# A change to a kernel

A Trainium2 kernel in raw Bass. Each change is traced through the code before it is run; then its result is given, and at the end why.

## The inputs

The reference program's inputs, by name, type and shape:

~~~text
x: float32 [128, 512]
src: int32 [2176]
dst: int32 [2176]
L0_gnn_W: float32 [8, 512, 64]
L0_gnn_a: float32 [8, 128, 1]
L0_ffn_r_w1: float32 [512, 128]
L0_ffn_r_b1: float32 [128]
L0_ffn_r_w2: float32 [128, 3]
L0_ffn_r_b2: float32 [3]
L0_ffn_wq0: float32 [512, 512]
L0_ffn_wk0: float32 [512, 512]
L0_ffn_wv0: float32 [512, 512]
L0_ffn_wo0: float32 [512, 512]
L0_ffn_wq1: float32 [512, 512]
L0_ffn_wk1: float32 [512, 256]
L0_ffn_wv1: float32 [512, 256]
L0_ffn_wo1: float32 [512, 512]
L0_ffn_wq2: float32 [512, 512]
L0_ffn_wk2: float32 [512, 64]
L0_ffn_wv2: float32 [512, 64]
L0_ffn_wo2: float32 [512, 512]
L1_gnn_norm1_g: float32 [512]
L1_gnn_norm1_b: float32 [512]
L1_gnn_norm2_g: float32 [512]
L1_gnn_norm2_b: float32 [512]
L1_gnn_W_conv: float32 [512, 512]
L1_gnn_b_conv: float32 [512]
L1_gnn_Wq: float32 [512, 512]
L1_gnn_Wk: float32 [512, 512]
L1_gnn_Wv: float32 [512, 512]
L1_gnn_Wo: float32 [512, 512]
L1_gnn_proj: float32 [256, 64]
L1_ffn_w_q: float32 [512, 512]
L1_ffn_keys: float32 [8, 256, 2, 32]
L1_ffn_weight_down_embed: float32 [2048, 512]
L1_ffn_weight_up_embed: float32 [2048, 512]
L2_gnn_virt_h: float32 [1, 512]
L2_gnn_virt_edge_index: int32 [2, 1]
L2_gnn_Wq: float32 [512, 512]
L2_gnn_Wk: float32 [512, 512]
L2_gnn_Wv: float32 [512, 512]
L2_gnn_bn_gamma: float32 [512]
L2_gnn_bn_beta: float32 [512]
L2_ffn_gate_Wk: float32 [512, 512]
L2_ffn_gate_bk: float32 [512]
L2_ffn_expert_queries: float32 [8, 512]
L2_ffn_Wqkv: float32 [8, 1536, 512]
L2_ffn_bqkv: float32 [8, 1536]
L2_ffn_Wo: float32 [8, 512, 512]
L2_ffn_bo: float32 [8, 512]
L2_ffn_g1: float32 [8, 512]
L2_ffn_be1: float32 [8, 512]
L2_ffn_W1: float32 [8, 64, 512]
L2_ffn_bf1: float32 [8, 64]
L2_ffn_W2: float32 [8, 512, 64]
L2_ffn_bf2: float32 [8, 512]
L2_ffn_g2: float32 [8, 512]
L2_ffn_be2: float32 [8, 512]
L3_gnn_W1: float32 [512, 512]
L3_gnn_b1: float32 [512]
L3_gnn_W2: float32 [512, 512]
L3_gnn_b2: float32 [512]
L3_gnn_W3: float32 [512, 512]
L3_gnn_b3: float32 [512]
L3_ffn_router_w: float32 [512, 8]
L3_ffn_router_b: float32 [8]
L3_ffn_Wi: float32 [8, 512, 2048]
L3_ffn_Wh: float32 [8, 512, 2048]
L3_ffn_b: float32 [8, 2048]
L3_ffn_Wo: float32 [8, 512, 512]
L3_ffn_bo: float32 [8, 512]
~~~

## The kernel

This version passes the check below. Parts that the changes do not touch are left out, as marked.

~~~python
from contextlib import ExitStack
import concourse.bass as bass
from concourse import mybir
F32 = mybir.dt.float32
BF16 = mybir.dt.bfloat16
I32 = mybir.dt.int32
U32 = mybir.dt.uint32
ALU = mybir.AluOpType
ACT = mybir.ActivationFunctionType
AX = mybir.AxisListType
P = 128
D = 512
CH = D // P
H = 8
DH = D // H
EDGES_PER_PARTITION = 2176 // P
EPS = 1e-5
SUBLAYERS = 8
PERF_N = 64
PERF_M = 256
PERF_EPS = 1e-6
KV_BANKS = (0, 1, 2, 6)
KEYS = 256
TOPK = 16
PICKS = TOPK * TOPK
E = 8
F2 = 64
NEG = -3.0e38
GAT_NEG = -9000000000000000.0
BV, BO, G1, BE1, G2 = range(5)
N1G, N1B, N2G, N2B, BCONV, BNG, BNB, GATEB, GCNB1, GCNB2 = range(10)
DENSE_USED = {
# ... lines 33 to 40 left out
DENSE = list(DENSE_USED)
SLOTS = 6
STEPS = {
# ... lines 44 to 75 left out
STEP_BASE = {}
# ... lines 77 to 81 left out
def build(nc, A, out):
    ctx = ExitStack()
    signals = {}
    def sig(name):
        name = STEP_BASE.get(name, (name, 0))[0]
        if name not in signals:
            signals[name] = ctx.enter_context(nc.semaphore(name))
        return signals[name]
    def at(name, value):
        return sig(name), STEP_BASE.get(name, (name, 0))[1] + value
    with ctx:
        def sb(name, shape, dt=F32):
            return ctx.enter_context(nc.sbuf_tensor(name, shape, dt))
        ps = ctx.enter_context(nc.psum_tensor("ps", [P, 8, 512], F32))
# ... lines 96 to 103 left out
        r_b2 = sb("r_b2", [1, 3])
        attn_a = erows[:, 0, 0:2, :]
        cols = sb("cols", [P, 10, CH])
        proj_t = sb("proj_t", [P, PERF_M])
        keys_t = sb("keys_t", [P, 2, KEYS])
        bqk = sb("bqk", [P, E * 8])
        bf1 = sb("bf1", [F2, E])
        eq_t = sb("eq_t", [P, CH, E])
        be2 = sb("be2", [E, D])
        gcn_b3 = sb("gcn_b3", [P, D])
        router_w = sb("router_w", [P, CH, E])
        router_b = sb("router_b", [P, E])
        lstm_b = sb("lstm_b", [P, E * 16])
        lstm_hb = sb("lstm_hb", [P, E * 16])
        lstm_bo = sb("lstm_bo", [E, D])
        ident = sb("ident", [P, P])
        iota_i = sb("iota_i", [P, P], I32)
        iota_f = sb("iota_f", [P, P])
        minus_half = sb("minus_half", [P, CH])
        ones = sb("ones", [P, P])
        src_i = sb("src_i", [P, EDGES_PER_PARTITION], I32)
        dst_i = sb("dst_i", [P, EDGES_PER_PARTITION], I32)
        src_f = sb("src_f", [P, EDGES_PER_PARTITION])
        dst_f = sb("dst_f", [P, EDGES_PER_PARTITION])
        one_hot = ew[:, 1, 0:EDGES_PER_PARTITION * P].bitcast(BF16).rearrange("p (a t n) -> p a t n", a=2, n=P)
        cnt_sd = sb("cnt_sd", [P, P])
        gat_cap = sb("gat_cap", [P, P])
        mean_sd = sb("mean_sd", [P, P])
        gcn_sd = sb("gcn_sd", [P, P])
        mean_ds = sb("mean_ds", [P, P])
        gcn_ds = sb("gcn_ds", [P, P])
        mean_col = sb("mean_col", [P, 1])
        deg_col = sb("deg_col", [P, 1])
        dis_col = sb("dis_col", [P, 1])
        x = sb("x", [P, D])
        y = sb("y", [P, D])
        y_t = sb("y_t", [P, CH, P])
        z_t = sb("z_t", [P, CH, P])
        acc = sb("acc", [P, D])
        qk_t = sb("qk_t", [P, 2 * CH, P])
        v = sb("v", [P, H * (DH + 1)])
        prob_store = sb("prob_store", [P, 4 * 4 * (DH + 1)])
        prob = prob_store[:, 0:H * P].rearrange("p (h n) -> p h n", h=H)
        prob_t = sb("prob_t", [P, H, P])
        ctxv = sb("ctxv", [P, D])
        ctx_t = sb("ctx_t", [P, CH, P])
        t1 = sb("t1", [P, D])
        x1 = sb("x1", [P, D])
        x1_t = sb("x1_t", [P, CH, P])
        h1_t = sb("h1_t", [F2 + 1, P])
        h2 = sb("h2", [P, D])
        big = sb("big", [P, 2 * H * P])
        ln_st = sb("ln_st", [P, 6])
        half_st = sb("half_st", [P, 2, 6])
        ln_mv = sb("ln_mv", [P, 2])
        ln_var = sb("ln_var", [P, 1])
        ln_rstd = sb("ln_rstd", [P, 1])
        bn_st = sb("bn_st", [P, CH, 6])
        bn_mv = sb("bn_mv", [P, CH, 2])
        bn_var = sb("bn_var", [P, CH])
        bn_rstd = sb("bn_rstd", [P, CH])
        bn_scale = sb("bn_scale", [P, CH])
        bn_shift = sb("bn_shift", [P, CH])
        nmax = sb("nmax", [P, H])
        nmax_s = sb("nmax_s", [P, H])
        rsum = sb("rsum", [P, H])
        rinv = sb("rinv", [P, H])
        s_cat = sb("s_cat", [P, 40])
        gat_l = sb("gat_l", [40, P])
        gat_r = sb("gat_r", [40, H, P])
        r_mean = sb("r_mean", [P, CH])
        r_hcol = sb("r_hcol", [P, 1])
        r_p = sb("r_p", [1, 8])
        r_top = sb("r_top", [1, 8])
        selected = sb("selected", [1, 8], U32)
        small = sb("small", [P, 32])
        perf_r = sb("perf_r", [4, 2, PERF_N])
        perf_k2 = sb("perf_k2", [4, 2])
        topv = sb("topv", [P, 4, TOPK])
        topi = sb("topi", [P, 4, TOPK], U32)
        topif = sb("topif", [P, 4, TOPK])
        best = sb("best", [P, 4, TOPK])
        negbest = sb("negbest", [P, 4])
        picksum = sb("picksum", [P, H])
        pickinv = sb("pickinv", [P, H])
        gate8 = sb("gate8", [P, E])
        gated = sb("gated", [P, E])
        gidx = sb("gidx", [P, 8], U32)
        gidxf = sb("gidxf", [P, 8])
        gtop = sb("gtop", [P, 8])
        gated_t = sb("gated_t", [E, P])
        rg = sb("rg", [P, 1])
        def l2_wqk(u):
            return ew[:, u, 0:2 * CH * D].rearrange("p (c n) -> p c n", c=CH)
        def l2_wv(u):
            return ew[:, u, 2 * CH * D:3 * CH * D].rearrange("p (c n) -> p c n", c=CH)
        def wo_of(u):
            return ew[:, u, 3 * CH * D:4 * CH * D].rearrange("p (c n) -> p c n", c=CH)
        def l3_wi(u):
            return ew[:, u, 0:CH * D].rearrange("p (c n) -> p c n", c=CH)
        def l3_wgo(u):
            return ew[:, u, CH * D:3 * CH * D].rearrange("p (c n) -> p c n", c=CH)
        landed, so_far = {}, [0] * SLOTS
        for n, name in enumerate(DENSE):
            so_far[n % SLOTS] += 32 if name == "peer_tables" else 16
            landed[name] = so_far[n % SLOTS]
        def slot(name):
            return dense[:, DENSE.index(name) % SLOTS, :]
        def matrix(name, n=D):
            return slot(name)[:, 0:CH * n].rearrange("p (c n) -> p c n", c=CH)
        peer_down = slot("peer_tables")[:, 0:CH * PICKS].rearrange("p (c n) -> p c n", c=CH)
        peer_up = slot("peer_tables")[:, CH * PICKS:CH * PICKS + 2 * D].rearrange("p (c n) -> p c n", c=2)
        heads_v = v[:, :].rearrange("p (h e) -> p h e", h=H)
        pair_v = v[:, :].rearrange("p (g a e) -> p g a e", g=4, a=2)
        hd = ctxv[:, :].rearrange("p (g a d) -> p g a d", g=4, a=2)
        peer_work, peer_work2 = (tile[:, :].rearrange("p (b n) -> p b n", b=2) for tile in (t1, h2))
        wide = big[:, :].rearrange("p (a n) -> p a n", a=2)
        kv_sb = prob_store[:, :].rearrange("p (b n) -> p b n", b=4)
# ... lines 222 to 226 left out
        def bank(b):
            return ps[:, b, :]
        def bank_heads(b):
            return ps[:, b, :].rearrange("p (h d) -> p h d", h=H)
        def ctx_half(copy, a):
            r = slice(DH * a, DH * a + DH)
            pt = ps[r, a, 0:CH * PERF_N].rearrange("p (c n) -> p c n", c=CH)
            copy(x1_t[r, :, 0:PERF_N], pt)
            return copy(x1_t[r, :, PERF_N:P], pt[:, :, PERF_N - 1:PERF_N].broadcast_to([DH, CH, P - PERF_N]))
        def bank_chunks(b):
            return ps[:, b, :].rearrange("p (c n) -> p c n", c=CH)
# ... lines 238 to 251 left out
            def load_l2(e, u):
                sp.dma_start(l2_wqk(u), A["l2_wqk"][e]).then_inc(sig(f"l2_wqk_landed{u}"), 16)
                sp.dma_start(l2_wv(u), A["l2_wv"][e]).then_inc(sig(f"l2_wv_landed{u}"), 16)
                sp.dma_start(wo_of(u), A["l2_wo"][e]).then_inc(sig(f"l2_wo_landed{u}"), 16)
                sp.dma_start(ew1[:, u], A["l2_w1"][e]).then_inc(sig(f"l2_small_landed{u}"), 16)
                sp.dma_start(ew2[:, u], A["l2_w2"][e]).then_inc(sig(f"l2_small_landed{u}"), 16)
            def load_l2_rows(e, u):
                sp.dma_start(erows[:, u], A["l2_rows"][e].rearrange("(a r) n -> a r n", a=1)
                             .broadcast_to([P, 5, D])).then_inc(sig(f"l2_rows_landed{u}"), 16)
            def load_l3(e, u):
                sp.dma_start(l3_wi(u), A["l3_wi"][e][:, :, 0:D]).then_inc(sig(f"l3_wi_landed{u}"), 16)
                sp.dma_start(l3_wgo(u), A["l3_wi"][e][:, :, 2 * D:4 * D]).then_inc(sig(f"l3_wgo_landed{u}"), 16)
                sp.dma_start(wo_of(u), A["l3_wo"][e]).then_inc(sig(f"l3_wo_landed{u}"), 16)
# ... lines 265 to 299 left out
            def reload_wqk(n):
                sp.wait_ge(*at("l2_qk_projected", n * 2 - 2))
                sp.dma_start(l2_wqk(n % 2), A["l2_wqk"][n]).then_inc(sig(f"l2_wqk_landed{n % 2}"), 16)
            def reload_wv(n):
                sp.wait_ge(*at("l2_v_projected", n - 1))
                sp.dma_start(l2_wv(n % 2), A["l2_wv"][n]).then_inc(sig(f"l2_wv_landed{n % 2}"), 16)
            reload_wqk(2)
            reload_wqk(3)
            reload_wv(2)
            for n in range(2, E):
                u = n % 2
                sp.wait_ge(*at("l2_o_projected", n * 2 - 2))
                sp.dma_start(wo_of(u), A["l2_wo"][n]).then_inc(sig(f"l2_wo_landed{u}"), 16)
                if n + 2 < E:
                    reload_wqk(n + 2)
                sp.wait_ge(*at("l2_h2_projected", n - 1))
                sp.dma_start(ew1[:, u], A["l2_w1"][n]).then_inc(sig(f"l2_small_landed{u}"), 16)
                sp.dma_start(ew2[:, u], A["l2_w2"][n]).then_inc(sig(f"l2_small_landed{u}"), 16)
                if n + 1 < E:
                    reload_wv(n + 1)
                sp.wait_ge(*at("l2_expert_added", n - 1))
                load_l2_rows(n, u)
            for u in range(2):
                sp.wait_ge(*at("l2_qk_projected", 2 * (E - 1 + u)))
                sp.wait_ge(*at("l2_v_projected", E - 1 + u))
                sp.wait_ge(*at("l2_o_projected", 2 * (E - 1 + u)))
                load_l3(u, u)
            with sp.Fori(1, E // 2) as i:
                for u in range(2):
                    n = i * 2 + u
                    sp.wait_ge(*at("l3_gates_projected", n * 3 - 3))
                    sp.dma_start(l3_wi(u), A["l3_wi"][n][:, :, 0:D]).then_inc(sig(f"l3_wi_landed{u}"), 16)
                    sp.dma_start(l3_wgo(u), A["l3_wi"][n][:, :, 2 * D:4 * D]).then_inc(sig(f"l3_wgo_landed{u}"), 16)
                    sp.wait_ge(*at("l3_o_projected", n - 1))
                    sp.dma_start(wo_of(u), A["l3_wo"][n]).then_inc(sig(f"l3_wo_landed{u}"), 16)
            for s, value in (("router_landed", 64), ("params_landed", 48), ("late_params_landed", 160)):
                sp.wait_ge(*at(s, value))
            sp.wait_ge(*at("x_updated", SUBLAYERS))
            sp.dma_start(out, acc[:]).then_inc(sig("out_written"), 16)
            sp.wait_ge(*at("out_written", 16))
        @block.gpsimd
        def _(pool):
            pool.memset(ident[:], 0.0).then_inc(sig("pool_cleared"), 1)
            pool.memset(gat_r[:], 0.0).then_inc(sig("pool_cleared"), 1)
            pool.memset(minus_half[:], -0.5).then_inc(sig("const_ready"), 1)
            pool.memset(ones[:], 1.0).then_inc(sig("const_ready"), 1)
            pool.iota(iota_i[:], pattern=[[1, P]], base=0, channel_multiplier=0).then_inc(sig("iota_ready"), 1)
            pool.wait_ge(*at("pool_cleared", 2))
            pool.affine_select(out=ident[:], in_=ident[:], compare_op=ALU.not_equal, fill=1.0, base=0,
                               pattern=[[-1, P]], channel_multiplier=1).then_inc(sig("const_ready"), 1)
            pool.wait_ge(*at("const_ready", 3))
            for p0 in (0, 32):
                if p0:
                    pool.wait_ge(*at("gat_r_ready", 1))
                pool.affine_select(out=gat_r[p0:p0 + H], in_=gat_r[p0:p0 + H], compare_op=ALU.not_equal,
                                   fill=1.0, base=0, pattern=[[-1, H], [0, P]], channel_multiplier=1) \
                    .then_inc(sig("gat_r_ready"), 1)
            pool.wait_ge(*at("gat_r_ready", 2))
            def layer_norm_rstd(k):
                pool.wait_ge(*at("ln_var_ready", k + 1))
                pool.tensor_tensor(ln_rstd[:], ln_var[:], minus_half[:, 0:1], ALU.pow).then_inc(sig("ln_rstd_ready"), 1)
            def batch_norm_rstd(k):
                pool.wait_ge(*at("bn_var_ready", k + 1))
                pool.tensor_tensor(bn_rstd[:], bn_var[:], minus_half[:], ALU.pow).then_inc(sig("bn_rstd_ready"), 1)
            layer_norm_rstd(0)
            layer_norm_rstd(1)
            pool.wait_ge(*at("gcn_deg_ready", 1))
            pool.tensor_tensor(dis_col[:], deg_col[:], minus_half[:, 0:1], ALU.pow).then_inc(sig("gcn_dis_ready"), 1)
            layer_norm_rstd(2)
            batch_norm_rstd(0)
            batch_norm_rstd(1)
            layer_norm_rstd(3)
            def pair_sums(k):
                for h in (2 * k, 2 * k + 1):
                    if h % 2 == 0:
                        pool.wait_ge(*at("peer_top_ready", k + 1))
                    else:
                        pool.wait_ge(*at("peer_sum_ready", h))
                    pool.tensor_tensor(peer_all[:, h % 4, :].rearrange("p (i j) -> p i j", i=TOPK),
                                       topv[:, h % 4, :].unsqueeze(2).broadcast_to([P, TOPK, TOPK]),
                                       topif[:, h % 4, :].unsqueeze(1).broadcast_to([P, TOPK, TOPK]), ALU.add) \
                        .then_inc(sig("peer_sum_ready"), 1)
            def diagonal(k):
                pool.wait_ge(*at("peer_inv_ready", k + 1))
                if k:
                    pool.wait_ge(*at("peer_head_added", 2 * k - 1))
                pool.tensor_scalar(x1_t[:, 0, :], ident[:], pickinv[:, 2 * k:2 * k + 1], None, ALU.mult) \
                    .then_inc(sig("peer_diag_ready0"), 1)
            for k in range(H // 2):
                pair_sums(k)
                if k >= 2:
                    diagonal(k - 2)
            diagonal(H // 2 - 2)
            diagonal(H // 2 - 1)
            layer_norm_rstd(4)
            batch_norm_rstd(2)
            layer_norm_rstd(5)
            def residual_rows(n, rows_value, u):
                pool.wait_ge(*at(f"l2_rows_landed{u}", rows_value))
                pool.tensor_tensor(erows[:, u, BO, :], erows[:, u, BO, :], y[:], ALU.add) \
                    .then_inc(sig("l2_residual_ready"), 1)
            def inner_norms(n, first):
                pool.wait_ge(*at("l2_var_ready", n * 2 + first))
                pool.tensor_tensor(ln_rstd[:], ln_var[:], minus_half[:, 0:1], ALU.pow).then_inc(sig("l2_rstd_ready"), 1)
            pool.wait_ge(*at("y_ready", 12))
            residual_rows(0, 16, 0)
            with pool.Fori(0, E // 2 - 1) as i:
                for u in range(2):
                    inner_norms(i * 2 + u, 1)
                    pool.wait_ge(*at("l2_prob_ready", i * 4 + (2 * u + 4)))
                    residual_rows(i * 2 + u + 1, i * 16 + 16 * (u + 1), 1 - u)
                    inner_norms(i * 2 + u, 2)
            inner_norms(E - 2, 1)
            pool.wait_ge(*at("l2_prob_ready", 2 * E))
            residual_rows(E - 1, 16 * (E // 2), 1)
            inner_norms(E - 2, 2)
            inner_norms(E - 1, 1)
            inner_norms(E - 1, 2)
            layer_norm_rstd(6)
            layer_norm_rstd(7)
        @block.scalar
        def _(act):
            for tile, name in ((src_i[:], "src"), (dst_i[:], "dst")):
                act.dma_start(tile, A[name]).then_inc(sig("edges_landed"), 16)
            act.preload_act_table(ACT.Exp)
            def layer_norm_t(k):
                for half in range(2):
                    act.wait_ge(*at("y_transposed", 2 * k + half + 1))
                    last = nc.scalar.copy(y_t[:, 2 * half:2 * half + 2, :].rearrange("p c n -> p (c n)"),
                                          ps[:, 7 - half, 0:2 * P])
                last.then_inc(sig("y_t_ready"), 1)
            def exps(scores_max, done, n, scale, halves=range(2)):
                for a in halves:
                    act.wait_ge(*at(scores_max, n * 2 + (a + 1)))
                    for g in range(4):
                        s = 4 * a + g
                        last = nc.scalar.activation(prob[:, s, :], ps[:, 3 + a, g * P:(g + 1) * P], ACT.Exp,
                                                    bias=nmax_s[:, s:s + 1], scale=scale, accum_out=rsum[:, s:s + 1])
                    last.then_inc(sig(done), 1)
            layer_norm_t(0)
            act.wait_ge(*at("gat_h_projected", 1))
            act.wait_ge(*at("gat_s_ready", 1))
            nc.scalar.copy(v[:, 0:D], bank(0)).then_inc(sig("gat_h_ready"), 1)
            act.wait_ge(*at("gat_scored", 1))
            for a in range(2):
                nc.scalar.mul(wide[:, a, 0:512], bank(3 + a), 0.2).then_inc(sig("gat_leak_ready"), 1)
            for h in range(H):
                if h % 4 == 0:
                    act.wait_ge(*at("gat_max_ready", h // 4 + 1))
                nc.scalar.activation(prob[:, h, :], prob[:, h, :], ACT.Exp, bias=nmax[:, h:h + 1],
                                     accum_out=rsum[:, h:h + 1]).then_inc(sig("gat_prob_ready"), 1)
            act.wait_ge(*at("gat_prob_transposed", 2))
            nc.scalar.copy(prob_t[:, 4:8, :].rearrange("p h n -> p (h n)"), bank(6)).then_inc(sig("gat_prob_t_ready1"), 1)
            act.wait_ge(*at("gat_out_ready", 1))
            nc.scalar.activation(t1[:], ctxv[:], ACT.Exp, bias=small[:, 0:1], accum_out=small[:, 1:2]) \
                .then_inc(sig("gat_exp_ready"), 1)
            layer_norm_t(1)
# ... lines 457 to 496 left out
            act.wait_ge(*at("peer_q_projected", 2))
            nc.scalar.mul(qk_t[:, 2:4, :].rearrange("p c n -> p (c n)"), ps[:, 5, 0:2 * P], (1.0 + EPS) ** -0.5) \
                .then_inc(sig("peer_q_rest_ready"), 1)
            act.preload_act_table(ACT.Gelu_apprx_tanh)
# ... lines 501 to 504 left out
            def diagonal(k):
                act.wait_ge(*at("peer_inv_ready", k + 1))
                if k:
                    act.wait_ge(*at("peer_head_added", 2 * k))
                nc.scalar.mul(x1_t[:, 1, :], ident[:], pickinv[:, 2 * k + 1:2 * k + 2]).then_inc(sig("peer_diag_ready1"), 1)
# ... lines 510 to 527 left out
            def q_bias(n):
                act.wait_ge(*at("l2_qk_projected", n * 2 + 1))
                for c in range(CH):
                    last = nc.scalar.activation(qk_t[:, c, :], ps[:, 0, c * P:(c + 1) * P], ACT.Identity,
                                                bias=bqk[:, bass.ds(n * 8 + c, 1)])
                last.then_inc(sig("l2_q_ready"), 1)
            def prob_t_copy(n):
                act.wait_ge(*at("l2_prob_transposed", n * 2 + 2))
                nc.scalar.copy(prob_t[:, 4:8, :].rearrange("p h n -> p (h n)"), bank(6)).then_inc(sig("l2_prob_t_ready1"), 1)
# ... lines 537 to 586 left out
            def lstm_act(n):
# ... lines 588 to 597 left out
                act.wait_ge(*at("l3_cell_ready", n + 1))
                nc.scalar.activation(prob_t[:, 4:8, :].rearrange("p c n -> p (c n)"), t1[:], ACT.Tanh, scale=0.5) \
                    .then_inc(sig("l3_cell_tanh_ready"), 1)
            with act.Fori(0, E) as n:
                lstm_act(n)
        @block.tensor
        def _(pe):
            def weights(name):
                pe.wait_ge(*at(f"dense_landed{DENSE.index(name) % SLOTS}", landed[name]))
            def keep_clock(b, times=8):
                for _ in range(times):
                    pe.matmul(ps[:, b, 3 * P:4 * P], ident[:], ident[:], start=True, stop=True)
            def layer_norm_transpose(k):
                for half in range(2):
                    pe.wait_ge(*at("y_ready", 2 * k + half + 1))
                    for c in range(2):
                        f = (2 * half + c) * P
                        last = pe.transpose(ps[:, 7 - half, c * P:(c + 1) * P], y[:, f:f + P], ident[:])
                    last.then_inc(sig("y_transposed"), 1)
            def project_term(b, in_t, w, c):
                return pe.matmul(bank(b), in_t[:, c, :], w[:, c, :], start=(c == 0), stop=(c == CH - 1))
            def project(b, in_t, w):
                for c in range(CH):
                    last = project_term(b, in_t, w, c)
                return last
            def project_t(b, in_t, w, chunks=CH, first=0, n=P):
                for m in range(chunks):
                    for c in range(CH):
                        last = pe.matmul(ps[:, b, m * n:(m + 1) * n], w[:, c, (first + m) * P:(first + m + 1) * P],
                                         in_t[:, c, 0:n], start=(c == 0), stop=(c == CH - 1))
                return last
            def scores(done):
                for g in range(4):
                    for a in range(2):
                        r = slice(DH * a, DH * a + DH)
                        last = pe.matmul(ps[:, 3 + a, g * P:(g + 1) * P], qk_t[r, g, :], qk_t[r, CH + g, :],
                                         start=True, stop=True)
                        if g == 3:
                            last.then_inc(sig(done), 1)
            def transpose_half(ready, done, n, a, b):
                pe.wait_ge(*at(ready, n * 2 + (a + 1)))
                for g in range(4):
                    last = pe.transpose(ps[:, b, g * P:(g + 1) * P], prob[:, 4 * a + g, :], ident[:])
                last.then_inc(sig(done), 1)
            def attend(b, ready0, ready1, n):
                for a in range(2):
                    pe.wait_ge(*at((ready0, ready1)[a], n + 1))
                for g in range(4):
                    for a in range(2):
                        h = 2 * g + a
                        last = pe.matmul(ps[DH * a:DH * a + DH, b, g * P:(g + 1) * P], v[:, h * DH:(h + 1) * DH],
                                         prob_t[:, 4 * a + g, :], start=True, stop=True)
                return last
            def transpose_rows(b, rows):
                for c in range(CH):
                    last = pe.transpose(ps[:, b, c * P:(c + 1) * P], rows[:, c * P:(c + 1) * P], ident[:])
                return last
            pe.wait_ge(*at("const_ready", 3))
# ... lines 656 to 704 left out
            def selected_weights(name):
                pe.wait_ge(*at(f"gqa_{name}_landed", 16))
                k = ("wq", "wk", "wv", "wo").index(name)
                return ew[:, 0, k * CH * D:(k + 1) * CH * D].rearrange("p (c n) -> p c n", c=CH)
# ... lines 709 to 744 left out
            def performer_products(w):
                for g in range(4):
                    last = pe.matmul(ps[:, 4 + 2 * w + g // 2, (g % 2) * PERF_M:(g % 2 + 1) * PERF_M],
                                     qk_t[:, 4 * w + g, :], proj_t[:], start=True, stop=True)
                last.then_inc(sig("perf_k_products" if w else "perf_q_products"), 1)
# ... lines 750 to 820 left out
            for r in range(4):
                rows = slice(32 * r, 32 * r + 32)
                for q in range(2):
                    last = pe.matmul(ps[:, 1 + r, q * KEYS:(q + 1) * KEYS], qk_t[rows, q, :], keys_t[rows, q, :],
                                     start=True, stop=True, tile_position=(32 * r, 0))
                last.then_inc(sig("peer_sim_ready"), 1)
# ... lines 827 to 880 left out
            def expert_q(u, parts):
                for m in parts:
                    for c in range(CH):
                        last = pe.matmul(ps[:, 0, m * P:(m + 1) * P], l2_wqk(u)[:, c, m * P:(m + 1) * P],
                                         y_t[:, c, :], start=(c == 0), stop=(c == CH - 1))
                if m == CH - 1:
                    last.then_inc(sig("l2_qk_projected"), 1)
            def expert_k(u, parts):
                for m in parts:
                    for c in range(CH):
                        last = pe.matmul(ps[:, 1, m * P:(m + 1) * P], l2_wqk(u)[:, c, (CH + m) * P:(CH + m + 1) * P],
                                         y_t[:, c, :], start=(c == 0), stop=(c == CH - 1))
                if m == CH - 1:
                    last.then_inc(sig("l2_qk_projected"), 1)
            def expert_v(u, parts):
                for c in parts:
                    last = project_term(2, y_t, l2_wv(u), c)
                if c == CH - 1:
                    last.then_inc(sig("l2_v_projected"), 1)
            def expert_scores(n):
                pe.wait_ge(*at("l2_q_ready", n + 1))
                pe.wait_ge(*at("l2_k_ready", n + 1))
                scores("l2_scored")
            def probs_t(n, parts):
                for a in parts:
                    transpose_half("l2_prob_ready", "l2_prob_transposed", n, a, 5 + a)
            def expert_attend(n, b):
                pe.wait_ge(*at("l2_v_ready", n + 1))
                if b == 7:
                    pe.wait_ge(*at("l2_h2_ready", n + 1))
                attend(b, "l2_prob_t_ready0", "l2_prob_t_ready1", n).then_inc(sig("l2_attended"), 1)
            def expert_o(n, u, it):
                pe.wait_ge(*at("l2_ctx_t_ready", n + 1))
                pe.wait_ge(*at(f"l2_wo_landed{u}", it * 16 + 16))
                for half in range(2):
                    for c in range(CH):
                        last = pe.matmul(ps[:, 5 + half, 0:D // 2], ctx_t[:, c, :],
                                         wo_of(u)[:, c, half * D // 2:(half + 1) * D // 2],
                                         start=(c == 0), stop=(c == CH - 1))
                    last.then_inc(sig("l2_o_projected"), 1)
            def x1_transposes(n):
                for c in range(CH):
                    if c % 2 == 0:
                        pe.wait_ge(*at("l2_x1_ready", n * 2 + (c // 2 + 1)))
                    last = pe.transpose(ps[:, 7, c * P:(c + 1) * P], x1[:, c * P:(c + 1) * P], ident[:])
                last.then_inc(sig("l2_x1_transposed"), 1)
            def expert_h1(n, u, it):
                pe.wait_ge(*at("l2_x1_t_ready", n + 1))
                pe.wait_ge(*at(f"l2_small_landed{u}", it * 32 + 32))
                for c in range(CH):
                    last = pe.matmul(ps[0:F2, 7, 0:P], ew1[:, u, c, :], x1_t[:, c, :], start=(c == 0), stop=(c == CH - 1))
                last.then_inc(sig("l2_h1_projected"), 1)
            def expert_h2(n, u):
                pe.wait_ge(*at("l2_h1_ready", n + 1))
                pe.matmul(bank(7), h1_t[:], ew2[:, u, :], start=True, stop=True).then_inc(sig("l2_h2_projected"), 1)
# ... lines 936 to 1007 left out
                    last.then_inc(sig("gcn_h_projected"), 1)
                for half in range(2):
                    pe.wait_ge(*at(f"gcn_h_ready{half}", k + 1))
                    if k < 2:
                        for c in range(2):
                            last = pe.matmul(ps[:, 1 + 2 * half, c * P:(c + 1) * P],
                                             ctxv[:, (2 * half + c) * P:(2 * half + c + 1) * P], gcn_sd[:],
                                             start=True, stop=True)
                    else:
                        last = pe.matmul(ps[:, 1 + 2 * half, 0:D // 2], gcn_sd[:], ctxv[:, half * D // 2:(half + 1) * D // 2],
                                         start=True, stop=True)
                    last.then_inc(sig("gcn_mixed"), 1)
            keep_clock(7)
            layer_norm_transpose(7)
            pe.wait_ge(*at("y_t_ready", 8))
            def lstm_gates(n, u, it, gates=range(3)):
                for j in gates:
                    w, first, landed_by = ((l3_wi(u), 0, "l3_wi_landed"), (l3_wgo(u), 0, "l3_wgo_landed"),
                                           (l3_wgo(u), CH, "l3_wgo_landed"))[j]
                    if j < 2:
                        pe.wait_ge(*at(f"{landed_by}{u}", it * 16 + 16))
                    if not isinstance(n, int) or n > 0:
                        pe.wait_ge(*at("l3_gate_ready", n * 3 + (j - 2)))
                    project_t(j, y_t, w, first=first).then_inc(sig("l3_gates_projected"), 1)
            def lstm_out(n, u, it):
                pe.wait_ge(*at("l3_h_ready", n + 2))
                pe.wait_ge(*at(f"l3_wo_landed{u}", it * 16 + 16))
                if not isinstance(n, int) or n > 0:
                    pe.wait_ge(*at("l3_expert_added", n))
                project(3 + u, h_t[u], wo_of(u)).then_inc(sig("l3_o_projected"), 1)
            lstm_gates(0, 0, 0, (0,))
            for c in range(CH):
                last = pe.matmul(ps[:, 6, 0:E], y_t[:, c, :], router_w[:, c, :], start=(c == 0), stop=(c == CH - 1))
            last.then_inc(sig("router_scored"), 1)
            lstm_gates(0, 0, 0, (1,))
            pe.wait_ge(*at("lstm_gated_ready", 1))
            pe.transpose(ps[0:E, 5, 0:P], gated[:], ident[:]).then_inc(sig("lstm_gated_transposed"), 1)
            lstm_gates(0, 0, 0, (2,))
            pe.wait_ge(*at("lstm_gated_t_ready", 1))
            pe.matmul(bank(7), gated_t[:], lstm_bo[:], start=True, stop=True).then_inc(sig("lstm_bo_shared"), 1)
            lstm_gates(1, 1, 0)
            lstm_out(0, 0, 0)
            with pe.Fori(1, E // 2) as i:
                for u in range(2):
                    lstm_gates(i * 2 + u, u, i)
                    lstm_out(i * 2 + (u - 1), 1 - u, i + (u - 1))
            lstm_out(E - 1, 1, E // 2 - 1)
        @block.vector
        def _(dve):
            settle = dve.drain
            def layer_norm(k):
                settle()
                dve.bn_stats(ln_st[:], x[:])
                settle()
                dve.bn_aggr(ln_mv[:], ln_st[:])
                settle()
                dve.tensor_scalar_add(ln_var[:], ln_mv[:, 1:2], EPS).then_inc(sig("ln_var_ready"), 1)
                dve.wait_ge(*at("ln_rstd_ready", k + 1))
                for half in (slice(0, D // 2), slice(D // 2, D)):
                    dve.tensor_scalar(y[:, half], x[:, half], ln_mv[:, 0:1], ln_rstd[:], ALU.subtract, ALU.mult) \
                        .then_inc(sig("y_ready"), 1)
            def node_statistics(in_t, chunks=range(CH)):
                settle()
                for c in chunks:
                    dve.bn_stats(bn_st[:, c, :], in_t[:, c, :])
            def batch_norm(k, in_t, gamma, beta):
                settle()
                for c in range(CH):
                    dve.bn_aggr(bn_mv[:, c, :], bn_st[:, c, :])
                settle()
                dve.tensor_scalar_add(bn_var[:], bn_mv[:, :, 1], EPS).then_inc(sig("bn_var_ready"), 1)
                dve.tensor_tensor(bn_shift[:], bn_mv[:, :, 0], cols[:, gamma, :], ALU.mult)
                settle()
                dve.wait_ge(*at("bn_rstd_ready", k + 1))
                dve.tensor_tensor(bn_scale[:], bn_rstd[:], cols[:, gamma, :], ALU.mult)
                dve.tensor_tensor(bn_shift[:], bn_rstd[:], bn_shift[:], ALU.mult)
                settle()
                dve.tensor_tensor(bn_shift[:], cols[:, beta, :], bn_shift[:], ALU.subtract)
                settle()
                for c in range(CH):
                    dve.tensor_scalar(z_t[:, c, :], in_t[:, c, :], bn_scale[:, c:c + 1], bn_shift[:, c:c + 1],
                                      ALU.mult, ALU.add).then_inc(sig("bn_out_ready"), 1)
            def maxima(scored, done, n, scale):
                for a in range(2):
                    s = slice(4 * a, 4 * a + 4)
                    dve.wait_ge(*at(scored, n * 2 + (a + 1)))
                    dve.tensor_reduce(nmax[:, s], bank_chunks(3 + a), AX.X, ALU.max, negate=True)
                    settle()
                    dve.tensor_scalar(nmax_s[:, s], nmax[:, s], scale, None, ALU.mult).then_inc(sig(done), 1)
            def normalise(exps_done, done, n, halves=range(2)):
                for a in halves:
                    s = slice(4 * a, 4 * a + 4)
                    dve.wait_ge(*at(exps_done, n * 2 + (a + 1)))
                    dve.reciprocal(rinv[:, s], rsum[:, s])
                    settle()
                    dve.tensor_tensor(prob[:, s, :], prob[:, s, :], rinv[:, s].unsqueeze(2).broadcast_to([P, 4, P]),
                                      ALU.mult).then_inc(sig(done), 1)
            dve.memset(s_cat[:], 0.0)
            dve.memset(gat_l[:], 0.0)
            dve.memset(h1_t[:], 1.0)
            settle()
            dve.memset(gat_l[32:40], 1.0)
            dve.wait_ge(*at("x_landed", 16))
            layer_norm(0)
            dve.wait_ge(*at("edges_landed", 32))
            dve.wait_ge(*at("iota_ready", 1))
            dve.tensor_copy(src_f[:], src_i[:])
            dve.tensor_copy(dst_f[:], dst_i[:])
            dve.tensor_copy(iota_f[:], iota_i[:])
            settle()
            for k, ends in enumerate((src_f, dst_f)):
                dve.tensor_tensor(one_hot[:, k, :, :],
                                  iota_f[:].unsqueeze(1).broadcast_to([P, EDGES_PER_PARTITION, P]),
                                  ends[:].unsqueeze(2).broadcast_to([P, EDGES_PER_PARTITION, P]),
                                  ALU.is_equal).then_inc(sig("one_hot_ready"), 1)
            dve.wait_ge(*at("gat_h_projected", 1))
            dve.wait_ge(*at("gat_a_landed", 16))
            for k in range(2):
                dve.tensor_tensor(wide[:, k, 0:D], bank(0), attn_a[:, k, :], ALU.mult)
            settle()
            for k in range(2):
                dve.tensor_reduce(s_cat[:, 32 * k:32 * k + H], wide[:, k, 0:D].rearrange("p (h d) -> p h d", h=H),
                                  AX.X, ALU.add).then_inc(sig("gat_s_ready"), 1)
            settle()
            dve.memset(small[:, 2:3], 0.0).then_inc(sig("gat_a_used"), 1)
            dve.wait_ge(*at("gat_s_transposed", 1))
            dve.tensor_copy(gat_l[0:H], ps[0:H, 1, 0:P]).then_inc(sig("gat_lr_ready"), 1)
            dve.wait_ge(*at("gat_r_ready", 2))
            dve.tensor_tensor(gat_r[32:32 + H], gat_r[32:32 + H],
                              ps[32:32 + H, 1, 0:P].unsqueeze(1).broadcast_to([H, H, P]), ALU.mult) \
                .then_inc(sig("gat_lr_ready"), 1)
            dve.wait_ge(*at("edges_counted", 1))
            dve.wait_ge(*at("const_ready", 3))
            dve.tensor_copy(cnt_sd[:], ps[:, 5, 0:P]).then_inc(sig("counts_ready"), 1)
            dve.tensor_tensor(gat_cap[:], ps[:, 5, 0:P], ident[:], ALU.add)
            settle()
            dve.tensor_scalar(gat_cap[:], gat_cap[:], 1.0, -2.0 * GAT_NEG, ALU.min, ALU.mult)
            settle()
            dve.tensor_scalar(gat_cap[:], gat_cap[:], GAT_NEG, None, ALU.add)
            settle()
            for a in range(2):
                s = slice(4 * a, 4 * a + 4)
                dve.wait_ge(*at("gat_leak_ready", a + 1))
                dve.tensor_tensor(prob[:, s, :].rearrange("p h n -> p (h n)"), bank(3 + a), wide[:, a, 0:512], ALU.max)
                settle()
                dve.tensor_tensor(prob[:, s, :], prob[:, s, :], gat_cap[:].unsqueeze(1).broadcast_to([P, 4, P]), ALU.min)
                settle()
                dve.tensor_reduce(nmax[:, s], prob[:, s, :], AX.X, ALU.max, negate=True).then_inc(sig("gat_max_ready"), 1)
            dve.wait_ge(*at("gat_prob_transposed", 1))
            dve.tensor_copy(prob_t[:, 0:4, :].rearrange("p h n -> p (h n)"), bank(5)).then_inc(sig("gat_prob_t_ready0"), 1)
            dve.wait_ge(*at("gat_prob_ready", 8))
            dve.reciprocal(rinv[:], rsum[:])
            settle()
# ... lines 1161 to 1167 left out
            settle()
            dve.scalar_tensor_tensor(x[:], t1[:], small[:, 2:3], x[:], ALU.mult, ALU.add).then_inc(sig("x_updated"), 1)
            layer_norm(1)
            dve.memset(r_p[0:1, 3:8], -1.0)
# ... lines 1172 to 1239 left out
            def row_maxima(out, w):
                dve.tensor_reduce(out, ps[:, 4 + 2 * w:6 + 2 * w, :].rearrange("p b (g m) -> p (b g) m", m=PERF_M),
                                  AX.X, ALU.max).then_inc(sig("perf_kmax_ready" if w else "perf_qmax_ready"), 1)
# ... lines 1243 to 1296 left out
            dve.wait_ge(*at("peer_q_projected", 1))
            dve.tensor_scalar(qk_t[:, 0:2, :].rearrange("p c n -> p (c n)"), ps[:, 0, 0:2 * P], (1.0 + EPS) ** -0.5, None,
                              ALU.mult).then_inc(sig("peer_q_ready"), 1)
            def search(k):
# ... lines 1301 to 1343 left out
            def weight_sums(k):
                dve.reciprocal(pickinv[:, 2 * k:2 * k + 2], picksum[:, 2 * k:2 * k + 2]).then_inc(sig("peer_inv_ready"), 1)
# ... lines 1346 to 1355 left out
            dve.tensor_tensor(x[:], x[:], bank(0), ALU.add).then_inc(sig("x_updated"), 1)
            layer_norm(4)
            dve.memset(heads_v[:, :, DH:DH + 1], 1.0)
            dve.wait_ge(*at("exph_k_projected", 1))
            dve.tensor_copy(qk_t[:, CH:, :].rearrange("p c n -> p (c n)"), bank(1)).then_inc(sig("exph_k_ready"), 1)
            clip = 5.0 * DH ** 0.5
            for a in range(2):
                dve.wait_ge(*at("exph_scored", a + 1))
                dve.tensor_scalar(prob[:, 4 * a:4 * a + 4, :].rearrange("p h n -> p (h n)"), bank(3 + a), -clip, clip,
                                  ALU.max, ALU.min).then_inc(sig("exph_clipped"), 1)
            for a in range(2):
                s = slice(4 * a, 4 * a + 4)
                dve.wait_ge(*at("exph_exp_ready", a + 1))
                dve.tensor_tensor(prob_t[:, s, :], prob[:, s, :], cnt_sd[:].unsqueeze(1).broadcast_to([P, 4, P]), ALU.mult) \
                    .then_inc(sig("exph_weights_ready"), 1)
            dve.wait_ge(*at("exph_attended", 1))
            num = ps[:, 5:7, 0:4 * (DH + 1)].rearrange("p a (g e) -> p a g e", g=4)
            zz = small[:, 24:32].rearrange("p (a g) -> p a g", a=2)
            dve.tensor_scalar(zz, num[:, :, :, DH], 1e-6, None, ALU.add)
            settle()
            dve.reciprocal(zz, zz)
            settle()
            for a in range(2):
                last = dve.tensor_tensor(hd[:, :, a, :], num[:, a, :, 0:DH], zz[:, a, :].unsqueeze(2).broadcast_to([P, 4, DH]),
                                         ALU.mult)
            last.then_inc(sig("exph_h_ready"), 1)
            dve.wait_ge(*at("exph_h_transposed", 1))
            dve.tensor_tensor(ctx_t[:], y_t[:], bank_chunks(0), ALU.add)
            node_statistics(ctx_t)
            batch_norm(2, ctx_t, BNG, BNB)
            dve.wait_ge(*at("exph_out_transposed", 1))
            dve.tensor_tensor(x[:], x[:], bank(1), ALU.add).then_inc(sig("x_updated"), 1)
            layer_norm(5)
            def top2():
                dve.max(gtop[:], gate8[:])
                settle()
                dve.max_index(gidx[:], gtop[:], gate8[:])
                settle()
                dve.tensor_copy(gidxf[:], gidx[:])
                settle()
            def k_bias(n):
                dve.wait_ge(*at("l2_qk_projected", n * 2 + 2))
                for c in range(CH):
                    last = dve.tensor_scalar(qk_t[:, CH + c, :], ps[:, 1, c * P:(c + 1) * P],
                                             bqk[:, bass.ds(n * 8 + (CH + c), 1)], None, ALU.add)
                last.then_inc(sig("l2_k_ready"), 1)
            def v_bias(n, u, it):
                dve.wait_ge(*at(f"l2_rows_landed{u}", it * 16 + 16))
                dve.wait_ge(*at("l2_v_projected", n + 1))
                dve.tensor_tensor(v[:, 0:D], bank(2), erows[:, u, BV, :], ALU.add).then_inc(sig("l2_v_ready"), 1)
            def statistics(rows):
                settle()
                dve.bn_stats(ln_st[:], rows[:])
                aggregate(ln_st[:])
            def aggregate(stats):
                settle()
                dve.bn_aggr(ln_mv[:], stats)
                settle()
                dve.tensor_scalar_add(ln_var[:], ln_mv[:, 1:2], EPS).then_inc(sig("l2_var_ready"), 1)
            def prob_t_copy(n):
                dve.wait_ge(*at("l2_prob_transposed", n * 2 + 1))
                dve.tensor_copy(prob_t[:, 0:4, :].rearrange("p h n -> p (h n)"), bank(5)).then_inc(sig("l2_prob_t_ready0"), 1)
            def expert_dve(n, u, next_it, has_next, has_second):
                if has_next:
                    maxima("l2_scored", "l2_max_ready", n + 1, DH ** -0.5)
                    normalise("l2_exps_ready", "l2_prob_ready", n + 1, (0,))
                settle()
                dve.wait_ge(*at("l2_residual_ready", n + 1))
                for half in range(2):
                    r = slice(half * D // 2, (half + 1) * D // 2)
                    dve.wait_ge(*at("l2_o_projected", n * 2 + (half + 1)))
                    dve.tensor_tensor(t1[:, r], ps[:, 5 + half, 0:D // 2], erows[:, u, BO, r], ALU.add)
                    settle()
                    dve.bn_stats(half_st[:, half, :], t1[:, r])
                aggregate(half_st[:])
                dve.scalar_tensor_tensor(x1[:], t1[:], ln_mv[:, 0:1], erows[:, u, G1, :], ALU.subtract, ALU.mult)
                settle()
                dve.wait_ge(*at("l2_rstd_ready", n * 2 + 1))
                for half in (slice(0, D // 2), slice(D // 2, D)):
                    dve.scalar_tensor_tensor(x1[:, half], x1[:, half], ln_rstd[:], erows[:, u, BE1, half], ALU.mult,
                                             ALU.add).then_inc(sig("l2_x1_ready"), 1)
                if has_next:
                    normalise("l2_exps_ready", "l2_prob_ready", n + 1, (1,))
                if has_second:
                    k_bias(n + 2)
                if has_next:
                    if not has_second:
                        v_bias(n + 1, 1 - u, next_it)
                    prob_t_copy(n + 1)
                dve.wait_ge(*at("l2_h2_ready", n + 2))
                dve.tensor_tensor(t1[:], x1[:], h2[:], ALU.add)
                statistics(t1)
                dve.scalar_tensor_tensor(t1[:], t1[:], ln_mv[:, 0:1], erows[:, u, G2, :], ALU.subtract, ALU.mult)
                dve.wait_ge(*at("l2_rstd_ready", n * 2 + 2))
                dve.tensor_tensor(rg[:], ln_rstd[:], gated[:, bass.ds(n, 1)], ALU.mult)
                settle()
                dve.scalar_tensor_tensor(acc[:] if has_next else x[:], t1[:], rg[:], acc[:], ALU.mult, ALU.add) \
                    .then_inc(sig("l2_expert_added" if has_next else "x_updated"), 1)
                if has_second:
                    v_bias(n + 1, 1 - u, next_it)
            k_bias(0)
            maxima("l2_scored", "l2_max_ready", 0, DH ** -0.5)
            dve.wait_ge(*at("gate_scored", 1))
            dve.tensor_reduce(small[:, 2:3], ps[:, 5, 0:E], AX.X, ALU.max, negate=True)
            settle()
            dve.tensor_scalar(small[:, 0:1], small[:, 2:3], D ** -0.5, None, ALU.mult).then_inc(sig("gate_max_ready"), 1)
            normalise("l2_exps_ready", "l2_prob_ready", 0)
            dve.wait_ge(*at("gate_exp_ready", 1))
            dve.reciprocal(small[:, 2:3], small[:, 1:2])
            settle()
            dve.tensor_scalar(gate8[:], gate8[:], small[:, 2:3], None, ALU.mult)
            settle()
            top2()
            dve.tensor_scalar(gated[:], iota_f[:, 0:E], gidxf[:, 0:1], gtop[:, 0:1], ALU.is_equal, ALU.mult)
            dve.tensor_scalar(small[:, 8:16], iota_f[:, 0:E], gidxf[:, 1:2], gtop[:, 1:2], ALU.is_equal, ALU.mult)
            dve.tensor_tensor(small[:, 4:5], gtop[:, 0:1], gtop[:, 1:2], ALU.add)
            settle()
            dve.tensor_scalar(small[:, 4:5], small[:, 4:5], 1e-9, None, ALU.add)
            dve.tensor_tensor(gated[:], gated[:], small[:, 8:16], ALU.add)
            settle()
            dve.reciprocal(small[:, 4:5], small[:, 4:5])
            settle()
            dve.tensor_scalar(gated[:], gated[:], small[:, 4:5], None, ALU.mult).then_inc(sig("gated_ready"), 1)
            prob_t_copy(0)
            k_bias(1)
            dve.wait_ge(*at("gated_transposed", 1))
# ... lines 1482 to 1527 left out
            def lstm_cell(n, u):
                dve.wait_ge(*at("l3_gate_ready", n * 3 + 2))
                dve.scalar_tensor_tensor(t1[:], prob[:, 0:4, :].rearrange("p c n -> p (c n)"), 1.0,
                                         prob[:, 4:8, :].rearrange("p c n -> p (c n)"), ALU.add, ALU.mult) \
                    .then_inc(sig("l3_cell_ready"), 1)
                dve.wait_ge(*at("l3_cell_tanh_ready", n + 1))
                dve.scalar_tensor_tensor(h_t[u][:].rearrange("p c n -> p (c n)"),
                                         prob_t[:, 0:4, :].rearrange("p c n -> p (c n)"), 1.0,
                                         prob_t[:, 4:8, :].rearrange("p c n -> p (c n)"), ALU.add, ALU.mult) \
                    .then_inc(sig("l3_h_ready"), 1)
            def lstm_add(n, u):
                settle()
                dve.wait_ge(*at("l3_o_projected", n + 1))
                dve.scalar_tensor_tensor(acc[:], bank(3 + u), gate8[:, bass.ds(n, 1)], acc[:], ALU.mult, ALU.add) \
                    .then_inc(sig("l3_expert_added"), 1)
# ... lines 1543 to 1563 left out
    def by_partition(w):
        s = w.shape
        w = w.reshape(*s[:-2], s[-2] // P, P, s[-1])
        return np.moveaxis(w, -3, -2)
    def columns(w):
        return np.moveaxis(w.reshape(*w.shape[:-1], -1, P), -1, 0)
# ... lines 1570 to 1619 left out
def kernel(**inputs):
    import concourse.bacc as bacc
    from concourse.bass_utils import run_bass_kernel_spmd
    nc = bacc.Bacc("TRN2", target_bir_lowering=False, num_devices=1)
    arrays, aps = {}, {}
    for name, a in lay_out(inputs).items():
        arrays[f"in_{name}"] = a
        aps[name] = nc.dram_tensor(f"in_{name}", a.shape, mybir.dt.from_np(a.dtype), kind="ExternalInput").ap()
    out = nc.dram_tensor("out_x", (P, D), F32, kind="ExternalOutput").ap()
    build(nc, aps, out)
    r = run_bass_kernel_spmd(nc, [arrays], core_ids=[0])
    return r.results[0]["out_x"]
~~~

## The check

Each version is built for the chip and then run in the instruction-level simulator with its race detector on. The run must end, and the outputs must be finite and agree with the reference within bounds. A version can fail by a data race, a semaphore race, a deadlock, NaN or inf, wrong values, a read of memory that it has not written, or a refusal by the build. The simulator fills memory that was never written with NaN and refuses most reads of bytes that still belong to an earlier tile. The race detector takes semaphore waits and drains, with what follows from them, as order. Queue order serves between TensorE's matmuls and transposes, except in the row-tile case below; on another engine it does not order a compute instruction's write after an earlier compute instruction's read, whatever the distance. It also counts as data races, when nothing orders them, two engines on one PSUM bank and 32-partition quadrant, reads included; two matmuls from different row tiles of one tiling mode into one bank and quadrant; and two Pool instructions in which different Q7 cores both read or both write the same 16 partitions, the cores being counted from each operand's start partition. A wait on an engine's compute instruction covers its earlier compute instructions. Most reads of SBUF or PSUM bytes last written under another tensor's name are refused, padding included.

## Change 1, to the kernel above

~~~diff
--- before.py
+++ after.py
@@ -153,14 +153,12 @@
         h1_t = sb("h1_t", [F2 + 1, P])
         h2 = sb("h2", [P, D])
         big = sb("big", [P, 2 * H * P])
-        ln_st = sb("ln_st", [P, 6])
-        half_st = sb("half_st", [P, 2, 6])
+        ln_st = sb("ln_st", [P, 9])
+        half_st = sb("half_st", [P, 15])
         ln_mv = sb("ln_mv", [P, 2])
-        ln_var = sb("ln_var", [P, 1])
         ln_rstd = sb("ln_rstd", [P, 1])
-        bn_st = sb("bn_st", [P, CH, 6])
+        bn_st = sb("bn_st", [P, CH, 9])
         bn_mv = sb("bn_mv", [P, CH, 2])
-        bn_var = sb("bn_var", [P, CH])
         bn_rstd = sb("bn_rstd", [P, CH])
         bn_scale = sb("bn_scale", [P, CH])
         bn_shift = sb("bn_shift", [P, CH])
@@ -357,10 +355,10 @@
             pool.wait_ge(*at("gat_r_ready", 2))
             def layer_norm_rstd(k):
                 pool.wait_ge(*at("ln_var_ready", k + 1))
-                pool.tensor_tensor(ln_rstd[:], ln_var[:], minus_half[:, 0:1], ALU.pow).then_inc(sig("ln_rstd_ready"), 1)
+                pool.tensor_tensor(ln_rstd[:], ln_mv[:, 1:2], minus_half[:, 0:1], ALU.pow).then_inc(sig("ln_rstd_ready"), 1)
             def batch_norm_rstd(k):
                 pool.wait_ge(*at("bn_var_ready", k + 1))
-                pool.tensor_tensor(bn_rstd[:], bn_var[:], minus_half[:], ALU.pow).then_inc(sig("bn_rstd_ready"), 1)
+                pool.tensor_tensor(bn_rstd[:], bn_mv[:, :, 1], minus_half[:], ALU.pow).then_inc(sig("bn_rstd_ready"), 1)
             layer_norm_rstd(0)
             layer_norm_rstd(1)
             pool.wait_ge(*at("gcn_deg_ready", 1))
@@ -400,7 +398,7 @@
                     .then_inc(sig("l2_residual_ready"), 1)
             def inner_norms(n, first):
                 pool.wait_ge(*at("l2_var_ready", n * 2 + first))
-                pool.tensor_tensor(ln_rstd[:], ln_var[:], minus_half[:, 0:1], ALU.pow).then_inc(sig("l2_rstd_ready"), 1)
+                pool.tensor_tensor(ln_rstd[:], ln_mv[:, 1:2], minus_half[:, 0:1], ALU.pow).then_inc(sig("l2_rstd_ready"), 1)
             pool.wait_ge(*at("y_ready", 12))
             residual_rows(0, 16, 0)
             with pool.Fori(0, E // 2 - 1) as i:
@@ -1057,11 +1055,10 @@
             settle = dve.drain
             def layer_norm(k):
                 settle()
-                dve.bn_stats(ln_st[:], x[:])
-                settle()
-                dve.bn_aggr(ln_mv[:], ln_st[:])
-                settle()
-                dve.tensor_scalar_add(ln_var[:], ln_mv[:, 1:2], EPS).then_inc(sig("ln_var_ready"), 1)
+                dve.bn_stats(ln_st[:, 0:6], x[:])
+                settle()
+                dve.bn_aggr(ln_mv[:], ln_st[:]).then_inc(sig("ln_var_ready"), 1)
+                settle()
                 dve.wait_ge(*at("ln_rstd_ready", k + 1))
                 for half in (slice(0, D // 2), slice(D // 2, D)):
                     dve.tensor_scalar(y[:, half], x[:, half], ln_mv[:, 0:1], ln_rstd[:], ALU.subtract, ALU.mult) \
@@ -1069,13 +1066,13 @@
             def node_statistics(in_t, chunks=range(CH)):
                 settle()
                 for c in chunks:
-                    dve.bn_stats(bn_st[:, c, :], in_t[:, c, :])
+                    dve.bn_stats(bn_st[:, c, 0:6], in_t[:, c, :])
             def batch_norm(k, in_t, gamma, beta):
                 settle()
                 for c in range(CH):
-                    dve.bn_aggr(bn_mv[:, c, :], bn_st[:, c, :])
-                settle()
-                dve.tensor_scalar_add(bn_var[:], bn_mv[:, :, 1], EPS).then_inc(sig("bn_var_ready"), 1)
+                    last = dve.bn_aggr(bn_mv[:, c, :], bn_st[:, c, :])
+                last.then_inc(sig("bn_var_ready"), 1)
+                settle()
                 dve.tensor_tensor(bn_shift[:], bn_mv[:, :, 0], cols[:, gamma, :], ALU.mult)
                 settle()
                 dve.wait_ge(*at("bn_rstd_ready", k + 1))
@@ -1105,6 +1102,11 @@
             dve.memset(s_cat[:], 0.0)
             dve.memset(gat_l[:], 0.0)
             dve.memset(h1_t[:], 1.0)
+            for stats in (ln_st[:, 6:8], half_st[:, 12:14], bn_st[:, :, 6:8]):
+                dve.memset(stats, 0.0)
+            for stats in (ln_st[:, 8:9], half_st[:, 14:15]):
+                dve.memset(stats, D * EPS)
+            dve.memset(bn_st[:, :, 8:9], P * EPS)
             settle()
             dve.memset(gat_l[32:40], 1.0)
             dve.wait_ge(*at("x_landed", 16))
@@ -1405,13 +1407,12 @@
                 dve.tensor_tensor(v[:, 0:D], bank(2), erows[:, u, BV, :], ALU.add).then_inc(sig("l2_v_ready"), 1)
             def statistics(rows):
                 settle()
-                dve.bn_stats(ln_st[:], rows[:])
+                dve.bn_stats(ln_st[:, 0:6], rows[:])
                 aggregate(ln_st[:])
             def aggregate(stats):
                 settle()
-                dve.bn_aggr(ln_mv[:], stats)
-                settle()
-                dve.tensor_scalar_add(ln_var[:], ln_mv[:, 1:2], EPS).then_inc(sig("l2_var_ready"), 1)
+                dve.bn_aggr(ln_mv[:], stats).then_inc(sig("l2_var_ready"), 1)
+                settle()
             def prob_t_copy(n):
                 dve.wait_ge(*at("l2_prob_transposed", n * 2 + 1))
                 dve.tensor_copy(prob_t[:, 0:4, :].rearrange("p h n -> p (h n)"), bank(5)).then_inc(sig("l2_prob_t_ready0"), 1)
@@ -1426,7 +1427,7 @@
                     dve.wait_ge(*at("l2_o_projected", n * 2 + (half + 1)))
                     dve.tensor_tensor(t1[:, r], ps[:, 5 + half, 0:D // 2], erows[:, u, BO, r], ALU.add)
                     settle()
-                    dve.bn_stats(half_st[:, half, :], t1[:, r])
+                    dve.bn_stats(half_st[:, 6 * half:6 * half + 6], t1[:, r])
                 aggregate(half_st[:])
                 dve.scalar_tensor_tensor(x1[:], t1[:], ln_mv[:, 0:1], erows[:, u, G1, :], ALU.subtract, ALU.mult)
                 settle()
~~~

### Trace

1. The diff in order.
- Buffers: `ln_st` goes from 6 to 9 columns, `half_st` from `[P, 2, 6]` to `[P, 15]`, `bn_st` from `[P, CH, 6]` to `[P, CH, 9]`. `ln_var` and `bn_var` are gone.
- Pool `layer_norm_rstd` and `inner_norms` read `ln_mv[:, 1:2]`; `batch_norm_rstd` reads `bn_mv[:, :, 1]`.
- `layer_norm`: `bn_stats` writes `ln_st[:, 0:6]`; `bn_aggr` reads all 9 columns and increments `ln_var_ready`; the EPS add is removed.
- `node_statistics`: writes `bn_st[:, c, 0:6]`. `batch_norm`: the last of 4 `bn_aggr` increments `bn_var_ready`.
- Start of vector block: five memsets fill columns 6:9, 12:15 and 6:9 of each chunk.
- `statistics` and `aggregate`: the same rewrite with `l2_var_ready`.
- `expert_dve`: `half_st[:, 6 * half:6 * half + 6]`.

2. Arithmetic of the extra columns. `bn_stats` gives six numbers, and the old code fed six or twelve of them to `bn_aggr`. The usual layout is two triples, for the even and the odd elements: count, mean, count times variance. The Trainium skill does not say this, so it is an assumption. Under it `ln_st` holds (256, m0, M0), (256, m1, M1), (0, 0, 512·1e-5). Total count is 512. The mean is (256·m0 + 256·m1 + 0)/512, unchanged. The variance is (M0 + M1 + between-group term + 0.00512)/512 = var + 1e-5. That is the removed EPS add.

3. The same sum for the others. `half_st` has halves of 256 elements, so four triples of count 128 at columns 0:12, then (0, 0, D·EPS) at 12:15. Total count is 512, and 0.00512/512 = 1e-5. For `bn_st`, each chunk of `in_t[:, c, :]` is P = 128 wide in `ctx_t`, so the counts are 64 + 64 + 0 = 128, and `P * EPS` / 128 = 1e-5. All three constants match their counts.

4. Can a zero count give a division by zero? The zero triple is last. A pairwise merge divides by the running count, already 512 or 128. A one-pass formula divides by the total. Neither divides by the zero count alone. The between-group term for it is weighted by 0. No NaN follows from finite values.

5. Are 9 and 15 columns legal for `bn_aggr`? They are 3 and 5 triples. With a requirement of 6 per group the build would refuse or the tail would be misread. The Trainium skill gives no width rule for it. By the layout in step 2 the unit is a triple, so odd numbers of triples are natural. This remains the main residual risk. Output is still 2 columns.

6. Who writes the new columns before the first read? `dve.memset(stats, 0.0)` on `ln_st[:, 6:8]`, `half_st[:, 12:14]`, `bn_st[:, :, 6:8]`, then `D * EPS` on `ln_st[:, 8:9]` and `half_st[:, 14:15]`, then `P * EPS` on `bn_st[:, :, 8:9]`. The ranges are disjoint and cover 6, 7, 8 and 12, 13, 14. The existing `settle()` drains before `layer_norm(0)`. Do later writes destroy them? `bn_stats` writes 0:6 in `ln_st` and each `bn_st` chunk; in `half_st`, half 0 writes 0:6 and half 1 writes 6:12. Columns 12:15 survive all eight experts. All 15 and 9 columns are written, under the right names.

7. `layer_norm(k)` order. `settle`, `bn_stats`, `settle`, `bn_aggr` with the increment, `settle`, `wait_ge(ln_rstd_ready, k + 1)`. The Trainium skill's VectorE page warns that the implicit pipeline flush does not make a same-engine read-after-write safe. Here `ln_mv[:, 0:1]` is read by `tensor_scalar` only after an explicit drain. Pool reads `ln_mv[:, 1:2]` after `ln_var_ready` reaches k + 1, which is the completion of the writer itself. Values for k = 0: 1, k = 3: 4, k = 7: 8; still one increment a call.

8. Write-after-read on `ln_mv`, new because Pool now reads it. In `layer_norm(k)` the vector queue waits for `ln_rstd_ready` k + 1, raised by the Pool instruction that read it, before anything later writes `ln_mv`. From layer norm 5 into the experts, the wait for 6 precedes every `aggregate`. Closed.

9. Expert n = 0. `aggregate(half_st[:])` raises `l2_var_ready` to 1; Pool's `inner_norms(0, 1)` waits for 0·2+1 = 1. DVE's `scalar_tensor_tensor` reads `ln_mv[:, 0:1]` beside Pool's read of column 1: two reads, no conflict. DVE then waits `l2_rstd_ready` 1 before `x1` is scaled, so the second `bn_aggr` in `statistics(t1)` comes after Pool's first read. It raises 2; Pool waits 2; DVE waits 2 before `rg`. For n = 3 the values are 7 and 8, for n = 7 they are 15 and 16. Each write of `ln_mv` follows the preceding Pool read.

10. Does the moved increment expose `ln_rstd`? Pool overwrites it after `l2_var_ready` rises. Its last DVE readers (`x1` halves, or `rg`) are followed by a `settle()` before the incrementing `bn_aggr`: in `statistics`, and in the next trip before `half_st` stats. Pool's wait on the later instruction therefore covers those reads.

11. Did removing the add leave an undrained neighbour? In `aggregate` the drain follows `bn_aggr`, so `scalar_tensor_tensor` into `x1` or `t1` sees `ln_mv` settled. `t1` is overwritten in place after `bn_stats` read it, with two drains between. The next `bn_stats` into `half_st` comes after several drains from the old `bn_aggr` read. Closed.

12. `batch_norm(k)`. Four `bn_aggr` write disjoint `bn_mv[:, c, :]`; `last` is c = 3 and its completion covers the earlier three. `bn_shift` reads `bn_mv[:, :, 0]` after the `settle()`. Pool reads `bn_mv[:, :, 1]` after `bn_var_ready` k + 1, for k = 0, 1, 2. DVE's wait on `bn_rstd_ready` k + 1 comes before any later `bn_aggr`, closing the write-after-read. The old `bn_rstd` readers precede drains.

13. Operand legality. Pool reads SBUF only: `[P, 1]`, and `[P, CH]` at a step of 2 fp32 = 8 bytes, matching `minus_half` and `bn_rstd` in shape. Partitions start at 0, so each Q7 core stays on its own 16. Growth is 52 bytes a partition before padding, small; the total cannot be formed because the large declarations are left out.

14. Left-out lines may call `batch_norm`, `node_statistics` or name `ln_var`; they are unchanged and nothing printed shows a remaining use.

15. Weighing. No ordering fault was found: the riskiest new access is Pool's read of `ln_mv[:, 1:2]`, closed by `dve.wait_ge(*at("ln_rstd_ready", k + 1))` and the `l2_rstd_ready` waits. The remaining doubt is `bn_aggr` accepting an odd number of triples with a zero count. If it did not, a refusal or wrong values would come first. The forecast is a pass.

Verdict before the run: it passes the check (chance of passing: 86 in 100).

### Result

The version passed the check. It also gave the right result on a Trainium2 chip.

## Why change 1 passed

A near version produced NaN or inf:

~~~text
NonfiniteError: ln_mv has 128 nan elements, 100%
~~~

From that version to this one:

~~~diff
--- before.py
+++ after.py
@@ -1056,5 +1056,5 @@
             def layer_norm(k):
                 settle()
-                dve.bn_stats(ln_st[:, 3:9], x[:])
+                dve.bn_stats(ln_st[:, 0:6], x[:])
                 settle()
                 dve.bn_aggr(ln_mv[:], ln_st[:]).then_inc(sig("ln_var_ready"), 1)
@@ -1067,5 +1067,5 @@
                 settle()
                 for c in chunks:
-                    dve.bn_stats(bn_st[:, c, 3:9], in_t[:, c, :])
+                    dve.bn_stats(bn_st[:, c, 0:6], in_t[:, c, :])
             def batch_norm(k, in_t, gamma, beta):
                 settle()
@@ -1103,9 +1103,9 @@
             dve.memset(gat_l[:], 0.0)
             dve.memset(h1_t[:], 1.0)
-            for stats in (ln_st[:, 0:2], half_st[:, 0:2], bn_st[:, :, 0:2]):
+            for stats in (ln_st[:, 6:8], half_st[:, 12:14], bn_st[:, :, 6:8]):
                 dve.memset(stats, 0.0)
-            for stats in (ln_st[:, 2:3], half_st[:, 2:3]):
+            for stats in (ln_st[:, 8:9], half_st[:, 14:15]):
                 dve.memset(stats, D * EPS)
-            dve.memset(bn_st[:, :, 2:3], P * EPS)
+            dve.memset(bn_st[:, :, 8:9], P * EPS)
             settle()
             dve.memset(gat_l[32:40], 1.0)
@@ -1408,5 +1408,5 @@
             def statistics(rows):
                 settle()
-                dve.bn_stats(ln_st[:, 3:9], rows[:])
+                dve.bn_stats(ln_st[:, 0:6], rows[:])
                 aggregate(ln_st[:])
             def aggregate(stats):
@@ -1428,5 +1428,5 @@
                     dve.tensor_tensor(t1[:, r], ps[:, 5 + half, 0:D // 2], erows[:, u, BO, r], ALU.add)
                     settle()
-                    dve.bn_stats(half_st[:, 3 + 6 * half:9 + 6 * half], t1[:, r])
+                    dve.bn_stats(half_st[:, 6 * half:6 * half + 6], t1[:, r])
                 aggregate(half_st[:])
                 dve.scalar_tensor_tensor(x1[:], t1[:], ln_mv[:, 0:1], erows[:, u, G1, :], ALU.subtract, ALU.mult)
~~~

The riskiest point is the place of the added triple (count 0, mean 0, `D * EPS`) in what `bn_aggr` reads. In this version `bn_stats` writes `ln_st[:, 0:6]` and the memsets fill columns 6 to 8, so the real counts come first: 256 + 256, then 0. The third value adds 0.00512/512 = 1e-5 to the variance, as the removed EPS add did.

The near version put the same triple first, in columns 0:3, with `bn_stats` in `ln_st[:, 3:9]`. Its columns were all written and its sums over counts were the same, yet its message is `ln_mv has 128 nan elements, 100%`. The lines that differ only move the triple. The likely mechanism is a running merge that divides by the count so far: 0 after a leading empty group, but 512 when it comes last. `ln_mv` holds 256 elements, so the 128 are likely one column as read by one instruction; the message names no reader.

`half_st` (12:15) and each `bn_st` chunk (6:9) keep the same order. The rule comes from the message and the contrast of the two runs. Ordering is closed by `dve.wait_ge(*at("ln_rstd_ready", k + 1))` and the `l2_rstd_ready` and `bn_rstd_ready` waits, which hold back the next write of the statistics until Pool has read them. The near version on a chip: not run.

The trace in hindsight. The forecast was right. Step 4 decided it: "The zero triple is last. A pairwise merge divides by the running count", which is the property that the near version lacked. The triple layout and the merge were an assumption there.

Step 1 is false in "five memsets": the loops issue 3 + 2 and the line for `bn_st[:, :, 8:9]` one more, six in all. Step 6 lists all six ranges correctly.

The result settles step 5's doubt: 9 and 15 columns with a zero count last are accepted and give right values, on the chip too. Step 3 showed width 128 only for `ctx_t`; the other `batch_norm` calls are in left-out lines, as step 14 allows. The 52 bytes of step 13 recount correctly: 72 added, 20 removed.

To carry over. When a constant is folded into `bn_aggr` as an extra zero-count group, check that it comes after groups with a real count, besides checking that its value divided by the total count gives the constant.
